# A change to a kernel

A Trainium2 kernel in raw Bass. Each change is traced through the code before it is run; then its result is given, and at the end why.

## The inputs

From the reference program:

~~~python
kernel_name = 'mk_gnn_ffn_d1_gnn_r8_44c12b'
~~~

The reference program's inputs, by name, type and shape:

~~~text
x: float32 [6250, 256]
src: int32 [106250]
dst: int32 [106250]
edge_type_400: int32 [106250]
L0_gnn_rel1: float32 [400, 256]
L0_gnn_W_in1: float32 [256, 256]
L0_gnn_W_out1: float32 [256, 256]
L0_gnn_W_loop1: float32 [256, 256]
L0_gnn_b1: float32 [256]
L0_gnn_rel2: float32 [400, 256]
L0_gnn_W_in2: float32 [256, 256]
L0_gnn_W_out2: float32 [256, 256]
L0_gnn_W_loop2: float32 [256, 256]
L0_gnn_b2: float32 [256]
L0_gnn_res: float32 [1]
L0_gnn_mu_w: float32 [256, 256]
L0_gnn_mu_b: float32 [256]
L0_ffn_Wr: float32 [256, 8]
L0_ffn_br: float32 [8]
L0_ffn_W1: float32 [8, 256, 512]
L0_ffn_b1: float32 [8, 512]
L0_ffn_W2: float32 [8, 512, 256]
L0_ffn_b2: float32 [8, 256]
L0_ffn_gamma: float32 [256]
L0_ffn_beta: float32 [256]
~~~

## The kernel

This version passes the check below. Parts that the changes do not touch are left out, as marked.

~~~python
from contextlib import ExitStack
import concourse.bass as bass
from concourse import mybir
ALU = mybir.AluOpType
# ... lines 5 to 10 stand in the diff
ds = bass.ds
P = 128
NODES, DIM = 6250, 256
DC = DIM // P
CHUNK = 2 * P
CHUNKS = -(-NODES // CHUNK)
NODES_PAD = CHUNKS * CHUNK
EDGES = 106250
HALF = EDGES // 2
GROUP = 4
RING = 16
GROUPS_IN_RING = RING // GROUP
TILES_HALF = -(-HALF // (P * RING)) * RING
TILES = 2 * TILES_HALF
GROUPS = TILES // GROUP
STEPS = TILES // RING
WIN = 64
HOT_ACT = 2
WINDOWS = -(-NODES // WIN)
ACC_W = NODES_PAD
assert NODES - 1 + WIN <= ACC_W
FAR = 16384
RELS = 400
TYPE_ROWS = GROUPS // 2
assert TYPE_ROWS <= P
# ... lines 36 to 42 stand in the diff
TOP = 2
EPS = 1e-5
DEEP = 4
BUFS = 4
CAPACITY = float(-(-NODES * 5 // (4 * EXPERTS)))
def wait_past(eng, sem, value):
    if not isinstance(value, int) or value > 0:
        eng.wait_ge(sem, value)
# ... lines 51 to 54 left out
def over_chunks(eng, *stages, ring=2, deep=None):
# ... lines 56 to 63 left out
    last = max(lag for lag, _ in stages)
# ... lines 65 to 72 left out
class Scope:
# ... lines 74 to 80 left out
    def sb(self, name, shape, dt=F32):
        return self.ctx.enter_context(self.nc.sbuf_tensor(f"{self.name}_{name}", shape, dt))
    def ps(self, name, shape, dt=F32):
        return self.ctx.enter_context(self.nc.psum_tensor(f"{self.name}_{name}", shape, dt))
    def sem(self, name):
        self.sems.append(self.nc.alloc_semaphore(f"{self.name}_{name}"))
        return self.sems[-1]
def rows_of(dram, c):
    return dram[ds(c * CHUNK, CHUNK), :].rearrange("(j p) d -> p j d", p=P)
def product(pe, out, a, b, first=True, last=True):
# ... lines 91 to 102 stand in the diff
        gmin = group_max[:, 0]
        gmax = group_max[:, 1]
        half_at = s.sb("half_at", [P, GROUPS])
        acc_at = s.sb("acc_at", [P, GROUPS])
        span = s.sb("span", [P, GROUPS])
# ... lines 108 to 110 left out
        e_t = s.sb("e_t", [P, BUFS, DC, CHUNK])
        stats = s.sb("stats", [P, BUFS, 2, 6])
        mv = s.sb("mv", [P, BUFS, 2, 2])
        rstd = s.sb("rstd", [P, BUFS, 2])
# ... lines 115 to 120 stand in the diff
        zeroed = s.sem("zeroed")
        chain = s.sem("chain")
        reduced = s.sem("reduced")
        x_in = [s.sem(f"x_in{b}") for b in range(BUFS)]
# ... lines 125 to 132 left out
        block = ctx.enter_context(nc.Block())
        @block.sync
        def _(sp):
            sp.dma_start(dst_i[:], dst_tiles).then_inc(dst_in, 16)
            sp.dma_start(types_i[0:TYPE_ROWS], types.rearrange("(p k) -> p k", p=TYPE_ROWS)).then_inc(types_in, 16)
            sp.dma_start(K["res"][:], res.partition_broadcast(P)).then_inc(res_in, 16)
            sp.dma_start(K["src"][:], src_tiles).then_inc(src_in, 16)
            def load(c, b, n):
                wait_past(sp, emb_done, c + 1 - BUFS)
                sp.dma_start(x_rows[:, b], rows_of(x, c)).then_inc(x_in[b], 16)
            def store(c, b, n):
                sp.wait_ge(emb_done, c + 1)
                sp.dma_start(rows_of(emb, c), e_rows[:, b]).then_inc(stored[b], 16)
                sp.wait_ge(copied, c + 1)
                sp.dma_start(emb_t[ds(c, 1)].rearrange("o p f -> p (o f)"),
                             e_t[:, b].rearrange("p k n -> p (k n)")).then_inc(stored[b], 16)
# ... lines 149 to 154 stand in the diff
        def _(pool):
            pool.memset(K["ident"][:], 0.0).then_inc(consts, 1)
            pool.memset(K["ones_r"][:].bitcast(F32), 1.0).then_inc(consts, 1)
# ... lines 158 to 170 stand in the diff
            pool.partition_all_reduce(group_max[:].rearrange("p h g -> p (h g)"),
                                      row_max[:].rearrange("p h g -> p (h g)"), P,
                                      bass.bass_isa.ReduceOp.max).then_inc(reduced, 1)
            def inverse_deviation(c, b, n):
                pool.wait_ge(mv_done, 2 * c + 2)
                wait_past(pool, emb_done, c + 1 - BUFS)
                pool.tensor_tensor(rstd[:, b], mv[:, b, :, 1], K["eps"][:], ALU.add).then_inc(rstd_done, 1)
                pool.wait_ge(rstd_done, 2 * c + 1)
                pool.tensor_tensor(rstd[:, b], rstd[:, b], K["minus_half"][:, 0:2], ALU.pow).then_inc(rstd_done, 1)
            over_chunks(pool, (0, inverse_deviation), ring=BUFS)
        @block.vector
        def _(dve):
            dve.wait_ge(dst_in, 16)
# ... lines 184 to 189 stand in the diff
                                     ALU.is_lt, ALU.mult).then_inc(chain, 1)
            dve.wait_ge(chain, 4)
            for h, v in enumerate((neg, real)):
                dve.tensor_reduce(row_max[:, h], v[:].rearrange("p (g t) -> p g t", t=GROUP), AX_X,
                                  ALU.max).then_inc(chain, 1)
# ... lines 195 to 202 left out
            def normalize(c, b, n):
# ... lines 204 to 206 left out
                for j in range(2):
                    ins = dve.tensor_scalar(e_rows[:, b, j], x_rows[:, b, j], mv[:, b, j, 0:1],
                                            rstd[:, b, j:j + 1], ALU.subtract, ALU.mult)
# ... lines 210 to 216 stand in the diff
                              gmin.unsqueeze(2).to_broadcast([P, GROUPS, GROUP]), ALU.add).then_inc(chain, 1)
            dve.tensor_tensor(acc_at[:], half_at[:], gmin, ALU.subtract).then_inc(chain, 1)
            dve.tensor_copy(K["half_at"][:], half_at[:]).then_inc(chain, 1)
            dve.wait_ge(chain, 10)
            dve.tensor_copy(K["acc_at"][:], acc_at[:]).then_inc(chain, 1)
# ... lines 222 to 235 stand in the diff
                for k in range(DC):
                    for j in range(2):
                        ins = pe.transpose(tr[b][:, k, j * P:(j + 1) * P],
                                           e_rows[:, b, j, k * P:(k + 1) * P], K["ident"][:])
                ins.then_inc(tr_done, 1)
            over_chunks(pe, (0, transpose), ring=BUFS)
        @block.scalar
        def _(act):
            def copy(c, b, n):
                act.wait_ge(tr_done, c + 1)
                wait_past(act, stored[b], 32 * n)
                act.copy(e_t[:, b], tr[b][:]).then_inc(copied, 1)
            def clear(c, b, n):
# ... lines 249 to 255 stand in the diff
        for lag, stage in stages:
            step = i + (q - lag) // GROUPS_IN_RING
            g = GROUPS_IN_RING * i + q - lag
            if not isinstance(g, int) or 0 <= g < GROUPS:
                stage(g, (q - lag) % GROUPS_IN_RING, step)
    apart = 2 if rolled else STEPS
    for i in range(apart):
        for q in range(GROUPS_IN_RING):
            turn(i, q)
    if rolled:
        with eng.Fori(apart, STEPS) as i:
            for q in range(GROUPS_IN_RING):
# ... lines 268 to 281 stand in the diff
        m_lo = s.sb("m_lo", [P, 2, GROUP, DIM], F32R)
        sel = s.sb("sel", [P, GROUPS_IN_RING, (GROUP + 1) * WIN], F32R)
        sums_sb = s.sb("sums_sb", [WIN, 2, DIM + 2])
        shifted = s.sb("shifted", [P, GROUP])
        win_base = s.sb("win_base", [P, 1])
        rg = [s.ps(f"rg{b}", [P, GROUP, DIM]) for b in range(2)]
        typ = [s.ps(f"typ{b}", [P, GROUP * P]) for b in range(2)]
# ... lines 289 to 297 stand in the diff
        hot_done = s.sem("hot_done")
        distances = s.sem("distances")
        hot_act = s.sem("hot_act")
# ... lines 301 to 312 left out
        win_selected = s.sem("win_selected")
        win_summed = s.sem("win_summed")
        win_added = s.sem("win_added")
# ... lines 316 to 326 stand in the diff
                    pool.indirect_dma_start(xg[:, GROUP * q + t, :], None, nodes,
                                            bass.IndirectOffsetOnAxis(ap=at, axis=0)).then_inc(gathered[q], 16)
            over_groups(pool, (0, gather))
        @block.scalar
# ... lines 331 to 338 stand in the diff
                wait_past(act, summed, g - 1)
                act.copy(m_hi[:, q % 2, :, 0:DIM], rg[q % 2][:]).then_inc(hi_done, 1)
            def distance(g, q, i):
                act.wait_ge(typ_done, g + 1)
                wait_past(act, rel_done, g - 1)
                for c in range(HOT_ACT):
                    act.activation(hot[:, q % 2, c], typ[q % 2][:], ACT.Abs,
                                   bias=K["minus_type"][:, c:c + 1]).then_inc(distances, 1)
            def one_hot(g, q, i):
                for c in range(HOT_ACT):
                    act.wait_ge(distances, HOT_ACT * g + c + 1)
                    ins = act.activation(hot[:, q % 2, c], hot[:, q % 2, c].bitcast(F32), ACT.Relu,
                                         bias=1.0, scale=-1.0)
                ins.then_inc(hot_act, 1)
# ... lines 353 to 357 left out
            with act.If(widest < WIN):
                over_groups(act, (0, distance), (2, high), (0, one_hot), (4, copy_sums))
            with act.Else():
# ... lines 361 to 384 stand in the diff
                dve.wait_ge(rel_done, g + 1)
                dve.tensor_tensor(rg[q % 2][:], xg[:, at, :], rg[q % 2][:], ALU.mult).then_inc(messages, 1)
            def low(g, q, i):
                dve.wait_ge(hi_done, g + 1)
                wait_past(dve, summed, g - 1)
                dve.tensor_tensor(m_lo[:, q % 2], rg[q % 2][:], m_hi[:, q % 2, :, 0:DIM].bitcast(F32),
                                  ALU.subtract).then_inc(lo_done, 1)
            def select(out, dst):
                return dve.tensor_tensor(out, K["node_iota"][:].unsqueeze(1).to_broadcast([P, GROUP, WIN]),
                                         dst.unsqueeze(2).to_broadcast([P, GROUP, WIN]), ALU.is_equal)
            def add(b, base, acc_at, added, counted):
                part = K["acc"][:, ds(acc_at, WIN), :]
                dve.tensor_tensor(part, part, sums_t[b][:, 0:DC, :].rearrange("p k n -> p n k"),
                                  ALU.add).then_inc(added, 1)
                if first:
                    part = K["deg"][:, ds(base, WIN)]
                    dve.tensor_tensor(part, part, sums_t[b][:, DC, :], ALU.add).then_inc(counted, 1)
            def short():
                def one_window(g, q, i):
                    wait_past(dve, summed, g + 1 - GROUPS_IN_RING)
                    select(sel[:, q, 0:GROUP * WIN].rearrange("p (t n) -> p t n", n=WIN),
                           K["dst_rel"][:, ds(GROUP * g, GROUP)]).then_inc(selected, 1)
                def add_window(g, q, i):
                    half_at = 0 if g < GROUPS // 2 else ACC_W
# ... lines 409 to 415 left out
            def long():
# ... lines 417 to 419 left out
                def pick_row(g, q, i):
                    if q % 2 == 0:
                        wait_past(dve, typ_done, g)
                        wait_past(dve, picked, 2 * i + q // 2)
                        dve.tensor_copy(pick[0:TYPE_ROWS], K["ident"][0:TYPE_ROWS, ds(2 * i + q // 2, 1)]
                                        .to_broadcast([TYPE_ROWS, P])).then_inc(picked, 1)
                def all_windows(g, q, i):
                    half_at = dve.value_load(K["half_at"][0:1, ds(g, 1)], min_val=0, max_val=ACC_W)
                    dve.memset(win_base[:], -float(WIN)).then_inc(win_step, 1)
                    with dve.Fori(0, WINDOWS) as w:
                        dve.wait_ge(win_step, g * (2 * WINDOWS + 1) + 2 * w + 1)
                        dve.tensor_scalar(win_base[:], win_base[:], float(WIN), None, ALU.add).then_inc(win_step, 1)
                        dve.wait_ge(win_step, g * (2 * WINDOWS + 1) + 2 * w + 2)
                        dve.tensor_scalar(shifted[:], K["dst"][:, ds(GROUP * g, GROUP)], win_base[:, 0:1], None,
                                          ALU.subtract).then_inc(win_step, 1)
                        dve.wait_ge(win_step, g * (2 * WINDOWS + 1) + 2 * w + 3)
                        select(sel[:, q, 0:GROUP * WIN].rearrange("p (t n) -> p t n", n=WIN), shifted[:]).then_inc(win_selected, 1)
                        dve.wait_ge(win_summed, g * WINDOWS + w + 1)
                        add(0, w * WIN, half_at + w * WIN, win_added, win_deg)
                over_groups(dve, (0, pick_row), (2, message), (0, one_hot), (2, low), (3, all_windows), rolled=True)
                dve.wait_ge(win_added, GROUPS * WINDOWS + 1)
            widest = dve.value_load(K["span"][0:1, 0:1], min_val=0, max_val=2 * FAR)
            with dve.If(widest < WIN):
                short()
            with dve.Else():
# ... lines 445 to 451 stand in the diff
                wait_past(pe, hot_act, g - 1)
                if isinstance(g, int):
                    row = K["ident_r"][0:TYPE_ROWS, g // 2:g // 2 + 1].to_broadcast([TYPE_ROWS, P])
                else:
                    pe.wait_ge(picked, 2 * i + q // 2 + 1)
                    row = pick[0:TYPE_ROWS, :]
                pe.matmul(typ[q % 2][:], row, K["typ"][0:TYPE_ROWS, q % 2 * GROUP * P:(q % 2 + 1) * GROUP * P],
                          start=True, stop=True).then_inc(typ_done, 1)
            def relation_rows(g, q, i):
# ... lines 461 to 471 stand in the diff
                    pe.wait_ge(selected, g + 1)
                    pe.wait_ge(lo_done, g + 1)
                    wait_past(pe, acc_added, g - 1)
                    if first:
                        wait_past(pe, deg_added, g - 1)
                    for t in range(GROUP):
                        lhs = sel[:, q, t * WIN:t * WIN + P]
                        pe.matmul(sums[q % 2][:], lhs, m_hi[:, q % 2, t, :], start=(t == 0), stop=False)
                        ins = pe.matmul(sums[q % 2][:, 0:DIM], lhs, m_lo[:, q % 2, t, :], start=False,
                                        stop=(t == GROUP - 1))
                    ins.then_inc(summed, 1)
                def turn_over(g, q, i):
                    pe.wait_ge(sums_copied, g + 1)
                    for k in range(DC):
                        ins = pe.transpose(sums_t[q % 2][:, k, :], sums_sb[:, q % 2, k * P:(k + 1) * P],
                                           K["ident"][0:WIN, 0:WIN])
                    if first:
                        ins = pe.transpose(sums_t[q % 2][:, DC, :],
                                           sums_sb[:, q % 2, DIM:DIM + 1].to_broadcast([WIN, P]),
                                           K["ident"][0:WIN, 0:WIN])
                    ins.then_inc(turned, 1)
                over_groups(pe, (0, spread_types), (1, relation_rows), (3, one_window), (4, turn_over))
            def long():
                def sum_window(q):
                    for k in range(DC):
                        for part in (m_hi, m_lo):
                            for t in range(GROUP):
                                ins = pe.matmul(sums_t[0][:, k, :], part[:, q % 2, t, k * P:(k + 1) * P],
                                                sel[:, q, t * WIN:(t + 1) * WIN], start=(part is m_hi and t == 0),
                                                stop=(part is m_lo and t == GROUP - 1))
                    if first:
                        for t in range(GROUP):
                            ins = pe.matmul(sums_t[0][:, DC, :], K["ones_r"][:], sel[:, q, t * WIN:(t + 1) * WIN],
# ... lines 505 to 522 left out
def phase_dense(nc, K, layer, prev_t, next_t, next_rows, W_in, W_out, W_loop, b, tail=None):
    first = layer == 0
    with ExitStack() as ctx:
# ... lines 526 to 530 left out
        rows = work[:, 1].rearrange("p b (j d) -> p b j d", j=2)
# ... lines 532 to 589 left out
        def part(k, c):
# ... lines 591 to 593 left out
        block = ctx.enter_context(nc.Block())
        def low_part(eng, h, c, b):
            eng.wait_ge(scaled_hi, 2 * c + h + 1)
            wait_past(eng, lin_done, c - 1)
            eng.tensor_tensor(scaled[1][:, b, h], sums(h, c).rearrange("p n k -> p k n"),
                              scaled[0][:, b, h].bitcast(F32), ALU.subtract).then_inc(scaled_lo[h], 1)
        @block.sync
        def _(sp):
# ... lines 602 to 611 left out
            def load(c, b, n, d, m):
                wait_past(sp, h_done, c + 1 - DEEP)
                sp.dma_start(prev[:, d].rearrange("p k n -> p (k n)"),
                             prev_t[ds(c, 1)].rearrange("o p f -> p (o f)")).then_inc(prev_in[d], 16)
# ... lines 616 to 623 left out
            def store_rows(c, b, n, d, m):
                sp.wait_ge(rows_done, c + 1)
                sp.dma_start(rows_of(next_rows, c), rows[:, b]).then_inc(rows_out[b], 16)
            def store_x2(c, b, n, d, m):
# ... lines 628 to 630 left out
                sp.dma_start(rows_of(xl_dram, c), rows[:, b]).then_inc(rows_out[b], 16)
# ... lines 632 to 642 left out
        def _(pool):
            def previous_low(c, b, n, d, m):
                pool.wait_ge(prev_hi, c + 1)
                wait_past(pool, lin_done, c - 1)
                pool.tensor_tensor(prev_parts[1][:, b], prev[:, d], prev_parts[0][:, b].bitcast(F32),
                                   ALU.subtract).then_inc(prev_lo, 1)
# ... lines 649 to 676 left out
        def _(dve):
# ... lines 678 to 693 left out
                dve.scalar_tensor_tensor(h_t[:, b], h_t[:, b], K["res"][:, 0:1], prev[:, d], ALU.mult,
                                         ALU.add).then_inc(h_done, 1)
# ... lines 696 to 705 left out
            def normalize(c, b, n, d, m):
# ... lines 707 to 709 left out
                for j in range(2):
                    ins = dve.tensor_scalar(rows[:, b, j], x2[:, b, j], mv[:, b, j, 0:1], rstd[:, b, j:j + 1],
# ... lines 712 to 725 left out
        def _(pe):
            pe.wait_ge(w_split, 2)
            def linear(c, b, n, d, m):
# ... lines 729 to 732 left out
                for o in range(DC):
# ... lines 734 to 737 left out
                    for h in range(2):
                        for k in range(DC):
                            ins = product(pe, lin[b][:, o, :], [v[:, h, k, cols] for v in w],
                                          [v[:, b, h, k] for v in scaled], False, h == 1 and k == DC - 1)
                ins.then_inc(lin_done, 1)
            def to_rows(c, b, n, d, m):
                pe.wait_ge(h_done, c + 1)
                wait_past(pe, rows_done, c - 1)
                for j in range(2):
                    for k in range(DC):
                        ins = pe.transpose(tr[b][:, j, k * P:(k + 1) * P], h_t[:, b, k, j * P:(j + 1) * P],
                                           K["ident"][:])
                ins.then_inc(tr_done, 1)
            def project(c, b, n, d, m):
                pe.wait_ge(h_lo, c + 1)
                wait_past(pe, x2_done, c - 1)
                for j in range(2):
                    for k in range(DC):
                        ins = product(pe, mu[b][:, j, :], [v[:, k, j * P:(j + 1) * P] for v in h_parts],
                                      [v[:, 3, k, :] for v in w], k == 0, k == DC - 1)
                ins.then_inc(mu_done, 1)
            def to_columns(c, b, n, d, m):
                pe.wait_ge(rows_done, c + 1)
                wait_past(pe, cols_hi, c - 1)
                for k in range(DC):
                    for j in range(2):
                        ins = pe.transpose(tr[b][:, k, j * P:(j + 1) * P], rows[:, b, j, k * P:(k + 1) * P],
# ... lines 765 to 771 left out
        def _(act):
# ... lines 773 to 826 left out
def phase_ffn(nc, K, x2_dram, xl_dram, W1, b1, W2, b2, gamma, beta, out):
    with ExitStack() as ctx:
        s = Scope(nc, ctx, "ffn")
        U = TOP * HC
        area = K["in_deg"][:]
        used = 0
        def carve(*shape, part):
# ... lines 834 to 837 left out
            at = part[:, used:used + size]
# ... lines 839 to 863 left out
        one = s.sb("one", [P, 8])
# ... lines 865 to 903 left out
        block = ctx.enter_context(nc.Block())
        @block.sync
        def _(sp):
            sp.dma_start(affine[:, 0], gamma.partition_broadcast(P)).then_inc(small_in, 16)
            sp.dma_start(affine[:, 1], beta.partition_broadcast(P)).then_inc(small_in, 16)
            sp.wait_ge(top_ready, 1)
            chosen = [sp.value_load(top_i[0:1, k:k + 1], min_val=0, max_val=EXPERTS - 1) for k in range(TOP)]
            for k, e in enumerate(chosen):
                sp.dma_start(w1_raw[:, k], W1[ds(e, 1)].rearrange("o (c p) f -> p (o c) f", p=P)).then_inc(w1_in[k], 16)
                sp.dma_start(b1_sb[:, k], b1[ds(e, 1)].rearrange("o (c p) -> p (o c)", p=P),
                             allow_slow_non_contiguous=True).then_inc(b1_in, 16)
            for k, e in enumerate(chosen):
                sp.dma_start(w2_raw[:, k], W2[ds(e, 1)].rearrange("o (c p) d -> p (o c) d", p=P)).then_inc(experts_in, 16)
                sp.dma_start(b2_sb[:, k], b2[ds(e, 1)].rearrange("o d -> (o d)").partition_broadcast(P)).then_inc(experts_in, 16)
            def load(c, b, n):
                wait_past(sp, o_done, c - 1)
                sp.dma_start(xl[:, b], rows_of(xl_dram, c)).then_inc(rows_in[b], 16)
                sp.dma_start(x2[:, b], rows_of(x2_dram, c)).then_inc(rows_in[b], 16)
            def store(c, b, n):
                sp.wait_ge(o_done, c + 1)
                sp.dma_start(rows_of(out, c), o[:, b]).then_inc(stored[b], 16)
            over_chunks(sp, (0, load), (2, store))
            for k in range(2):
                sp.wait_ge(stored[k], 16 * ((CHUNKS + 1 - k) // 2))
        @block.gpsimd
        def _(pool):
            pool.wait_ge(small_in, 32)
            pool.wait_ge(weighted, 4)
            def add_bias(c, b, n):
                pool.wait_ge(rows_in[b], 32 * (n + 1))
                pool.tensor_tensor(xl[:, b], xl[:, b], affine[:, 2].unsqueeze(1).to_broadcast([P, 2, DIM]),
                                   ALU.add).then_inc(biased, 1)
                pool.tensor_tensor(x2[:, b], x2[:, b], affine[:, 1].unsqueeze(1).to_broadcast([P, 2, DIM]),
                                   ALU.add).then_inc(biased, 1)
            def inverse_deviation(c, b, n):
                pool.wait_ge(mv_done, 2 * c + 2)
                wait_past(pool, z_done, 2 * c - 2)
                pool.tensor_tensor(rstd[:, b], mv[:, b, :, 1], K["eps"][:], ALU.add).then_inc(rstd_done, 1)
                pool.wait_ge(rstd_done, 2 * c + 1)
                pool.tensor_tensor(rstd[:, b], rstd[:, b], K["minus_half"][:, 0:2], ALU.pow).then_inc(rstd_done, 1)
            over_chunks(pool, (0, add_bias), (0, inverse_deviation))
        @block.vector
        def _(dve):
            links = 0
            def link(ins):
                nonlocal links
                links += 1
                ins.then_inc(routed, 1)
# ... lines 952 to 954 left out
            dve.tensor_copy(mean_b, mean[:].unsqueeze(2).to_broadcast([P, DC, P])).then_inc(mean_ready, 1)
            dve.wait_ge(logits_done, 1)
            link(dve.tensor_tensor(lg[:], route[:, 0:EXPERTS], K["br"][:], ALU.add))
            def softmax(turn):
                link(dve.tensor_reduce(one[:, 0:1], lg[:], AX_X, ALU.max))
                dve.tensor_scalar(lg[:], lg[:], one[:, 0:1], None, ALU.subtract).then_inc(shifted, 1)
# ... lines 961 to 972 left out
            dve.tensor_tensor(lg[:, 0:1], top[:, 1:2], top[:, 0:1], ALU.subtract).then_inc(shifted, 1)
# ... lines 974 to 977 left out
            for k in range(TOP):
                dve.wait_ge(w1_hi, k + 1)
                dve.tensor_tensor(w1[1][:, k], w1_raw[:, k], w1[0][:, k].bitcast(F32), ALU.subtract).then_inc(w1_lo, 1)
            dve.wait_ge(experts_in, 64)
            for k in range(TOP):
                dve.tensor_scalar(w2_raw[:, k], w2_raw[:, k], w_top[:, k:k + 1], None, ALU.mult).then_inc(weighted, 1)
            dve.tensor_scalar(affine[:, 2], b2_sb[:, 0], w_top[:, 0:1], None, ALU.mult).then_inc(weighted, 1)
            dve.wait_ge(weighted, 3)
            dve.scalar_tensor_tensor(affine[:, 2], b2_sb[:, 1], w_top[:, 1:2], affine[:, 2], ALU.mult,
                                     ALU.add).then_inc(weighted, 1)
            def w2_low(c, *place):
                if isinstance(c, int) and c == 0:
                    dve.wait_ge(w2_split, 1)
                    dve.tensor_tensor(w2[1], w2_raw, w2[0].bitcast(F32), ALU.subtract).then_inc(w2_split, 1)
            def low(half):
                def stage(c, b, n):
                    dve.wait_ge(hid_hi, 2 * c + half + 1)
                    at = slice(half * U // 2, (half + 1) * U // 2)
                    dve.tensor_tensor(hid[1][:, b, at], full[:, half], hid[0][:, b, at].bitcast(F32),
                                      ALU.subtract).then_inc(hid_lo, 1)
                return stage
            def moments(c, b, n):
                dve.wait_ge(down_done, c + 1)
                dve.wait_ge(biased, 2 * c + 2)
                dve.tensor_tensor(y[:, b], down[b][:], xl[:, b], ALU.add).then_inc(y_done, 1)
# ... lines 1003 to 1008 left out
            def finish(c, b, n):
                dve.wait_ge(rstd_done, 2 * c + 2)
                for j in range(2):
                    dve.tensor_scalar(y[:, b, j], y[:, b, j], mv[:, b, j, 0:1], rstd[:, b, j:j + 1],
                                      ALU.subtract, ALU.mult).then_inc(z_done, 1)
                dve.wait_ge(z_done, 2 * c + 2)
                dve.tensor_tensor(y[:, b], y[:, b], affine[:, 0].unsqueeze(1).to_broadcast([P, 2, DIM]),
                                  ALU.mult).then_inc(g_done, 1)
                dve.wait_ge(g_done, c + 1)
                wait_past(dve, stored[b], 16 * n)
                dve.tensor_tensor(o[:, b], y[:, b], x2[:, b], ALU.add).then_inc(o_done, 1)
            over_chunks(dve, (2, moments), (0, low(0)), (2, finish), (0, low(1)), (0, w2_low))
        @block.tensor
        def _(pe):
            pe.wait_ge(mean_ready, 1)
            for k in range(DC):
                ins = pe.matmul(route[:, 0:EXPERTS], mean_b[:, k], K["wr"][:, k], start=(k == 0), stop=(k == DC - 1))
            ins.then_inc(logits_done, 1)
            def widen(c, b, n):
                for u in range(U):
                    if isinstance(c, int) and c == 0 and u % HC == 0:
                        pe.wait_ge(w1_lo, u // HC + 1)
                    wait_past(pe, gelu_done, U * c + u - 3)
                    for k in range(DC):
                        ins = product(pe, up[u % 4][:, 0:CHUNK],
                                      [w[:, u // HC, k, (u % HC) * P:(u % HC + 1) * P] for w in w1],
                                      [K["ln_parts"][:, part, ds(c, 1), k].rearrange("p o n -> p (o n)") for part in range(2)],
                                      k == 0, k == DC - 1)
                    ins.then_inc(up_done, 1)
            def narrow(c, b, n):
                pe.wait_ge(hid_lo, 2 * c + 2)
                wait_past(pe, y_done, c - 1)
                if isinstance(c, int) and c == 0:
                    pe.wait_ge(w2_split, 2)
                for j in range(2):
                    for u in range(U):
                        ins = product(pe, down[b][:, j, :], [h[:, b, u, j * P:(j + 1) * P] for h in hid],
                                      [w[:, u // HC, u % HC] for w in w2],
                                      u == 0, u == U - 1)
                ins.then_inc(down_done, 1)
            over_chunks(pe, (0, widen), (1, narrow))
        @block.scalar
        def _(act):
            for turn in range(2):
                act.wait_ge(shifted, turn + 1)
                act.activation(ex[:], lg[:], ACT.Exp).then_inc(exp_done, 1)
            act.wait_ge(shifted, 3)
            act.activation(ex[:, 0:1], lg[:, 0:1], ACT.Exp).then_inc(exp_done, 1)
            for k in range(TOP):
                act.wait_ge(w1_in[k], 16)
                act.copy(w1[0][:, k], w1_raw[:, k]).then_inc(w1_hi, 1)
            act.wait_ge(b1_in, 16 * TOP)
            def w2_high(c, *place):
                if isinstance(c, int) and c == 0:
                    act.wait_ge(weighted, 2)
                    act.copy(w2[0], w2_raw).then_inc(w2_split, 1)
            def gelu(half):
                def stage(c, b, n):
                    wait_past(act, hid_lo, 2 * c + half - 1)
                    for v in range(U // 2):
                        u = half * U // 2 + v
                        act.wait_ge(up_done, U * c + u + 1)
                        act.activation(full[:, half, v], up[u % 4][:, 0:CHUNK], ACT.Gelu,
                                       bias=b1_sb[:, u // HC, u % HC:u % HC + 1]).then_inc(gelu_done, 1)
                return stage
            def high(half):
                def stage(c, b, n):
                    act.wait_ge(gelu_done, U * c + (half + 1) * U // 2)
                    wait_past(act, down_done, c - 1)
                    act.copy(hid[0][:, b, half * U // 2:(half + 1) * U // 2], full[:, half]).then_inc(hid_hi, 1)
                return stage
            over_chunks(act, (0, gelu(0)), (0, high(0)), (0, gelu(1)), (0, high(1)), (0, w2_high))
def build(nc, a, out):
    emb = nc.dram_tensor("emb", [NODES_PAD, DIM], F32, kind="Internal").ap()
# ... lines 1083 to 1088 stand in the diff
        K = {}
        def keep(name, shape, dt=F32):
            K[name] = ctx.enter_context(nc.sbuf_tensor(name, shape, dt))
        for name, shape, alias, alias_shape in (("acc", [P, 2 * ACC_W, DC], "ln_parts", [P, 2, CHUNKS, DC, CHUNK]),
                                                ("deg", [P, ACC_W], "in_deg", [P, ACC_W])):
            at = -(-nc.sbuf_base // 32) * 32
            keep(name, shape)
            K[alias] = nc.alloc_sbuf_tensor_at(alias, alias_shape, F32R, offset=at)
            assert nc.sbuf_base == at + 4 * shape[1] * (shape[2] if len(shape) == 3 else 1)
        keep("ident", [P, P])
        keep("ones_r", [P, P], F32R)
# ... lines 1100 to 1105 stand in the diff
        keep("node_iota", [P, WIN])
        keep("res", [P, 1])
        keep("node_sums", [P, DC, CHUNKS])
        with ExitStack() as edge_tables:
            for name, shape, dt in (("dst", [P, TILES], F32), ("dst_rel", [P, TILES], F32),
                                    ("acc_at", [P, GROUPS], I32),
# ... lines 1112 to 1122 stand in the diff
                    a["L0_gnn_b2"], (a["x"], a["L0_gnn_mu_w"], a["L0_gnn_mu_b"], x2, xl, a["L0_ffn_Wr"],
                                          a["L0_ffn_br"]))
        phase_ffn(nc, K, x2, xl, *(a["L0_ffn_" + n] for n in ("W1", "b1", "W2", "b2", "gamma", "beta")),
                  out)
def kernel(**inputs):
# ... lines 1128 to 1138 left out
    arrays["src"] = np.ascontiguousarray(by_tiles(arrays["src"], 0).T)
    arrays["edge_type_400"] = by_tiles(arrays["edge_type_400"], 0).reshape(-1)
    arrays["dst"] = np.ascontiguousarray(by_tiles(arrays["dst"], FAR).T)
# ... lines 1142 to 1150 left out
~~~

## The check

Each version is built for the chip and then run in the instruction-level simulator with its race detector on. The run must end, and the outputs must be finite and agree with the reference within bounds. A version can fail by a data race, a semaphore race, a deadlock, NaN or inf, wrong values, a read of memory that it has not written, or a refusal by the build. The simulator fills memory that was never written with NaN and refuses most reads of bytes that still belong to an earlier tile.

## Change 1, to the kernel above

~~~diff
--- before.py
+++ after.py
@@ -5,6 +5,7 @@
 ACT = mybir.ActivationFunctionType
 F32 = mybir.dt.float32
 I32 = mybir.dt.int32
+I16 = mybir.dt.int16
 U32 = mybir.dt.uint32
 F32R = mybir.dt.float32r
 AX_X = mybir.AxisListType.X
@@ -36,7 +37,10 @@
 FULL = RELS // P
 REST = RELS - FULL * P
 RCHUNKS = FULL + 1
-assert 0 < REST and 2 * REST <= P
+STRIPS = 2
+STRIP = P // STRIPS
+PART = GROUP * P // STRIPS
+assert 0 < 2 * REST <= 32 and REST & REST - 1 == 0
 HID = 512
 HC = HID // P
 EXPERTS = 8
@@ -91,12 +95,15 @@
     pe.matmul(out, a[1], b[0], start=first, stop=False)
     pe.matmul(out, a[0], b[1], start=False, stop=False)
     return pe.matmul(out, a[0], b[0], start=False, stop=last)
-def phase_setup(nc, K, x, dst_tiles, src_tiles, res, emb, emb_t, types):
+def phase_setup(nc, K, x, dst_tiles, src_tiles, res, emb, emb_t, types, types_16):
     with ExitStack() as ctx:
         s = Scope(nc, ctx, "set")
         dst_i = s.sb("dst_i", [P, TILES], I32)
         neg = s.sb("neg", [P, TILES])
         types_i = s.sb("types_i", [P, 2 * GROUP * P], I32)
+        types_h = s.sb("types_h", [P, 2 * GROUP * P], I16)
+        rows = s.sb("rows", [P, 4], I32)
+        no_type = s.sb("no_type", [P, 1])
         real = s.sb("real", [P, TILES])
         row_max = s.sb("row_max", [P, 2, GROUPS])
         group_max = s.sb("group_max", [P, 2, GROUPS])
@@ -115,6 +122,8 @@
         tr = [s.ps(f"tr{b}", [P, DC, CHUNK]) for b in range(BUFS)]
         dst_in = s.sem("dst_in")
         types_in = s.sem("types_in")
+        types_cast = s.sem("types_cast")
+        types_out = s.sem("types_out")
         res_in = s.sem("res_in")
         src_in = s.sem("src_in")
         consts = s.sem("consts")
@@ -149,6 +158,7 @@
             over_chunks(sp, (0, load), (3, store), ring=BUFS)
             sp.wait_ge(res_in, 16)
             sp.wait_ge(src_in, 16)
+            sp.wait_ge(types_out, 16 * STRIPS)
             for b in range(BUFS):
                 sp.wait_ge(stored[b], 32 * -(-(CHUNKS - b) // BUFS))
         @block.gpsimd
@@ -158,13 +168,14 @@
             pool.iota(K["type_of"][:], [[P, RCHUNKS]], base=0, channel_multiplier=1,
                       allow_small_or_imprecise_dtypes=True).then_inc(consts, 1)
             pool.memset(K["minus_half"][:], -0.5).then_inc(consts, 1)
+            pool.iota(rows[:, 0:1], [[0, 1]], base=0, channel_multiplier=1).then_inc(consts, 1)
             pool.memset(K["eps"][:], EPS).then_inc(consts, 1)
             pool.memset(K["zeros"][:], 0.0).then_inc(consts, 1)
             pool.iota(K["node_iota"][:], [[1, WIN]], base=0, channel_multiplier=0,
                       allow_small_or_imprecise_dtypes=True).then_inc(consts, 1)
             pool.iota(half_at[:], [[ACC_W, 2], [0, GROUPS // 2]], base=0, channel_multiplier=0,
                       allow_small_or_imprecise_dtypes=True).then_inc(consts, 1)
-            pool.wait_ge(consts, 8)
+            pool.wait_ge(consts, 9)
             pool.affine_select(out=K["ident"][:], in_=K["ident"][:], compare_op=ALU.not_equal, fill=1.0,
                                base=0, pattern=[[-1, P]], channel_multiplier=1).then_inc(consts, 1)
             pool.wait_ge(chain, 6)
@@ -184,6 +195,7 @@
             dve.tensor_copy(K["dst"][:], dst_i[:]).then_inc(chain, 1)
             dve.wait_ge(types_in, 16)
             dve.tensor_copy(K["typ"][0:TYPE_ROWS], types_i[0:TYPE_ROWS]).then_inc(chain, 1)
+            dve.tensor_copy(types_h[0:TYPE_ROWS], types_i[0:TYPE_ROWS]).then_inc(types_cast, 1)
             dve.wait_ge(chain, 1)
             dve.tensor_scalar(neg[:], K["dst"][:], -1.0, None, ALU.mult).then_inc(chain, 1)
             dve.scalar_tensor_tensor(real[:], K["dst"][:], float(FAR), K["dst"][:],
@@ -210,7 +222,7 @@
                 ins.then_inc(emb_done, 1)
             over_chunks(dve, (0, moments), (1, normalize), ring=BUFS)
             dve.wait_ge(reduced, 1)
-            dve.wait_ge(consts, 9)
+            dve.wait_ge(consts, 10)
             dve.tensor_tensor(span[:], gmax, gmin, ALU.add).then_inc(chain, 1)
             dve.tensor_tensor(K["dst_rel"][:].rearrange("p (g t) -> p g t", t=GROUP),
                               K["dst"][:].rearrange("p (g t) -> p g t", t=GROUP),
@@ -222,14 +234,21 @@
             dve.tensor_reduce(span_max[:], span[:], AX_X, ALU.max).then_inc(chain, 1)
             dve.wait_ge(chain, 12)
             dve.tensor_copy(K["span"][:], span_max[:]).then_inc(chain, 1)
-            dve.tensor_scalar(K["type_of"][32:64, FULL:], K["type_of"][32:64, FULL:], -32.0, None,
-                              ALU.add).then_inc(chain, 1)
-            dve.wait_ge(chain, 14)
+            dve.tensor_scalar(rows[:, 1:2], rows[:, 0:1], REST - 1, None, ALU.bitwise_and).then_inc(chain, 1)
+            dve.tensor_scalar(rows[:, 2:3], rows[:, 0:1], REST, None, ALU.bitwise_and).then_inc(chain, 1)
+            dve.tensor_scalar(rows[:, 3:4], rows[:, 0:1], 2 * REST, None, ALU.bitwise_and).then_inc(chain, 1)
+            dve.wait_ge(chain, 16)
+            dve.tensor_scalar(no_type[:], rows[:, 3:4], float(RELS), float(FULL * P), ALU.mult, ALU.add).then_inc(chain, 1)
+            dve.wait_ge(chain, 17)
+            dve.tensor_tensor(K["type_of"][:, FULL:], rows[:, 1:2], no_type[:], ALU.add).then_inc(chain, 1)
+            dve.tensor_scalar(K["is_low"][:], rows[:, 2:3], 1.0 / REST, None, ALU.mult).then_inc(chain, 1)
+            dve.tensor_scalar(K["is_high"][:], rows[:, 2:3], 0.0, None, ALU.is_equal).then_inc(chain, 1)
+            dve.wait_ge(chain, 20)
             dve.tensor_scalar(K["minus_type"][:], K["type_of"][:], -1.0, None, ALU.mult).then_inc(chain, 1)
             dve.tensor_copy(K["ident_r"][:], K["ident"][:]).then_inc(chain, 1)
         @block.tensor
         def _(pe):
-            pe.wait_ge(consts, 9)
+            pe.wait_ge(consts, 10)
             def transpose(c, b, n):
                 pe.wait_ge(emb_done, c + 1)
                 wait_past(pe, copied, c + 1 - BUFS)
@@ -249,7 +268,13 @@
                 for h in range(2):
                     act.copy(K["acc"][:, ds(h * ACC_W + c * CHUNK, CHUNK), :], K["zeros"][:]).then_inc(zeroed, 1)
                 act.copy(K["deg"][:, ds(c * CHUNK, CHUNK)], K["zeros"][:, :, 0]).then_inc(zeroed, 1)
-            act.wait_ge(consts, 8)
+            act.wait_ge(types_cast, 1)
+            for t in range(STRIPS):
+                act.dma_start(types_16[ds(t, 1)].rearrange("o (r k) -> r (o k)", r=TYPE_ROWS)
+                              .rearrange("r (h e) -> r h e", h=2),
+                              types_h[0:TYPE_ROWS].rearrange("r (h t e) -> r h t e", h=2, t=STRIPS)[:, :, t, :])\
+                   .then_inc(types_out, 16)
+            act.wait_ge(consts, 9)
             over_chunks(act, (0, copy), (0, clear), ring=BUFS)
 def over_groups(eng, *stages, rolled=False):
     def turn(i, q):
@@ -268,14 +293,16 @@
                 turn(i, q)
     for t in range(max(lag for lag, _ in stages)):
         turn(STEPS + t // GROUPS_IN_RING, t % GROUPS_IN_RING)
-def phase_edges(nc, K, layer, nodes, rel):
+def phase_edges(nc, K, layer, nodes, rel, types):
     first = layer == 0
     with ExitStack() as ctx:
         s = Scope(nc, ctx, f"edge{layer}")
         rel_hi = s.sb("rel_hi", [P, RCHUNKS, DIM], F32R)
         rel_lo = s.sb("rel_lo", [P, FULL, DIM], F32R)
         pick = s.sb("pick", [P, P], F32R)
-        hot = s.sb("hot", [P, 2, RCHUNKS, GROUP * P], F32R)
+        rest = s.sb("rest", [P, GROUPS_IN_RING // 2, 2, PART], I16)
+        hot = s.sb("hot", [P, 2, FULL, GROUP * P], F32R)
+        hot_rest = s.sb("hot_rest", [P, 2, PART], F32R)
         xg = s.sb("xg", [P, RING, DIM])
         rel_sb = xg[:, RING - RCHUNKS:RING, :]
         m_hi = s.sb("m_hi", [P, 2, GROUP, DIM + 2], F32R)
@@ -289,9 +316,9 @@
         small = [s.ps(f"small{b}", [P, 512]) for b in range(2)]
         sums = [v[:, 0:DIM + 2] for v in small]
         sums_t = [v[:, 512 - (DC + 1) * WIN:].rearrange("p (k n) -> p k n", n=WIN) for v in small]
-        rel_zero = s.sem("rel_zero")
         rel_in = s.sem("rel_in")
         rel_split = s.sem("rel_split")
+        rest_in = [s.sem(f"rest_in{b}") for b in range(2)]
         picked = s.sem("picked")
         typ_done = s.sem("typ_done")
         gathered = [s.sem(f"gathered{q}") for q in range(GROUPS_IN_RING)]
@@ -316,11 +343,20 @@
         win_deg = s.sem("win_deg")
         passed = s.sem("passed")
         block = ctx.enter_context(nc.Block())
+        @block.sync
+        def _(sp):
+            def load(g, q, i):
+                if q % 2 == 0:
+                    wait_past(sp, hot_done, g + 2 - GROUPS_IN_RING)
+                    sp.dma_start(rest[:, q // 2].rearrange("p a e -> p (a e)"),
+                                 types[:, ds(g * PART, 2 * PART)].unsqueeze(1).to_broadcast([STRIPS, STRIP, 2 * PART]))\
+                      .then_inc(rest_in[q // 2], 16)
+            over_groups(sp, (0, load))
         @block.gpsimd
         def _(pool):
             def gather(g, q, i):
                 if isinstance(g, int) and g == GROUPS_IN_RING - 1:
-                    pool.wait_ge(rel_split, 3)
+                    pool.wait_ge(rel_split, 5)
                 wait_past(pool, messages, g + 1 - GROUPS_IN_RING)
                 for t in range(GROUP):
                     at = K["src"][:, GROUP * g + t:GROUP * g + t + 1]
@@ -331,8 +367,7 @@
         def _(act):
             act.dma_start(rel_sb[:, 0:FULL, :], rel[0:FULL * P, :].rearrange("(c p) d -> p c d", p=P))\
                .then_inc(rel_in, 16)
-            act.wait_ge(rel_zero, 1)
-            for at in (0, 32):
+            for at in range(0, P, REST):
                 act.dma_start(rel_sb[at:at + REST, FULL, :], rel[FULL * P:RELS, :]).then_inc(rel_in, 16)
             def high(g, q, i):
                 act.wait_ge(messages, g + 1)
@@ -361,24 +396,30 @@
                 over_groups(act, (0, distance), (2, high), (0, one_hot), rolled=True)
         @block.vector
         def _(dve):
-            dve.memset(rel_sb[:, FULL, :], 0.0).then_inc(rel_zero, 1)
             dve.memset(sel[:].bitcast(F32), 0.0).then_inc(filled, 1)
             dve.memset(m_hi[:, :, :, DIM:].bitcast(F32), 0.0).then_inc(filled, 1)
             dve.wait_ge(filled, 2)
             dve.memset(m_hi[:, :, :, DIM:DIM + 1].bitcast(F32), 1.0).then_inc(filled, 1)
-            dve.wait_ge(rel_in, 48)
+            dve.wait_ge(rel_in, 16 * (1 + P // REST))
             dve.tensor_copy(rel_hi[:], rel_sb).then_inc(rel_split, 1)
             dve.wait_ge(rel_split, 1)
             dve.tensor_tensor(rel_lo[:], rel_sb[:, 0:FULL, :], rel_hi[:, 0:FULL, :].bitcast(F32),
                               ALU.subtract).then_inc(rel_split, 1)
-            dve.tensor_tensor(rel_hi[32:32 + REST, FULL, :], rel_sb[32:32 + REST, FULL, :],
-                              rel_hi[32:32 + REST, FULL, :].bitcast(F32), ALU.subtract).then_inc(rel_split, 1)
+            dve.wait_ge(rel_split, 2)
+            dve.tensor_tensor(rel_sb[:, 0, :], rel_sb[:, FULL, :], rel_hi[:, FULL, :].bitcast(F32),
+                              ALU.subtract).then_inc(rel_split, 1)
+            dve.wait_ge(rel_split, 3)
+            dve.tensor_scalar(rel_sb[:, 1, :], rel_sb[:, 0, :], K["is_low"][:], None, ALU.mult).then_inc(rel_split, 1)
+            dve.wait_ge(rel_split, 4)
+            dve.scalar_tensor_tensor(rel_hi[:, FULL, :], rel_hi[:, FULL, :].bitcast(F32), K["is_high"][:],
+                                     rel_sb[:, 1, :], ALU.mult, ALU.add).then_inc(rel_split, 1)
             def one_hot(g, q, i):
                 dve.wait_ge(distances, HOT_ACT * (g + 1))
-                for c in range(HOT_ACT, RCHUNKS):
-                    ins = dve.tensor_scalar(hot[:, q % 2, c], typ[q % 2][:], K["type_of"][:, c:c + 1], None,
-                                            ALU.is_equal)
-                ins.then_inc(hot_done, 1)
+                for c in range(HOT_ACT, FULL):
+                    dve.tensor_scalar(hot[:, q % 2, c], typ[q % 2][:], K["type_of"][:, c:c + 1], None, ALU.is_equal)
+                dve.wait_ge(rest_in[q // 2], 16 * (i + 1))
+                dve.tensor_scalar(hot_rest[:, q % 2], rest[:, q // 2, q % 2], K["type_of"][:, FULL:], None,
+                                  ALU.is_equal).then_inc(hot_done, 1)
             def message(g, q, i):
                 at = slice(GROUP * q, GROUP * (q + 1))
                 dve.wait_ge(gathered[q], 16 * GROUP * (i + 1))
@@ -445,7 +486,7 @@
                 long()
         @block.tensor
         def _(pe):
-            pe.wait_ge(rel_split, 3)
+            pe.wait_ge(rel_split, 5)
             pe.wait_ge(filled, 3)
             def spread_types(g, q, i):
                 wait_past(pe, hot_done, g - 1)
@@ -461,11 +502,16 @@
                 pe.wait_ge(hot_done, g + 1)
                 pe.wait_ge(hot_act, g + 1)
                 wait_past(pe, lo_done, g - 1)
-                for t in range(GROUP):
-                    for c in range(RCHUNKS):
-                        for part in (rel_hi, rel_lo) if c < FULL else (rel_hi,):
-                            ins = pe.matmul(rg[q % 2][:, t, :], hot[:, q % 2, c, t * P:(t + 1) * P], part[:, c, :],
-                                            start=(c == 0 and part is rel_hi), stop=(c == FULL))
+                for tiles in ((0, 2), (1, 3)):
+                    for h, t in enumerate(tiles):
+                        strip = slice(h * STRIP, (h + 1) * STRIP)
+                        pe.matmul(rg[q % 2][:, t, :], hot_rest[strip, q % 2, t % 2 * P:(t % 2 + 1) * P],
+                                  rel_hi[strip, FULL, :], start=True, stop=False)
+                    for t in tiles:
+                        for c in range(FULL):
+                            for part in (rel_hi, rel_lo):
+                                ins = pe.matmul(rg[q % 2][:, t, :], hot[:, q % 2, c, t * P:(t + 1) * P], part[:, c, :],
+                                                start=False, stop=(c == FULL - 1 and part is rel_lo))
                 ins.then_inc(rel_done, 1)
             def short():
                 def one_window(g, q, i):
@@ -1083,6 +1129,7 @@
     emb_t = nc.dram_tensor("emb_t", [CHUNKS, P, DC * CHUNK], F32, kind="Internal").ap()
     h = nc.dram_tensor("h", [NODES_PAD, DIM], F32, kind="Internal").ap()
     h_t = nc.dram_tensor("h_t", [CHUNKS, P, DC * CHUNK], F32, kind="Internal").ap()
+    types_16 = nc.dram_tensor("types_16", [STRIPS, GROUPS * PART], I16, kind="Internal").ap()
     x2 = nc.dram_tensor("x2", [NODES_PAD, DIM], F32, kind="Internal").ap()
     xl = nc.dram_tensor("xl", [NODES_PAD, DIM], F32, kind="Internal").ap()
     with ExitStack() as ctx:
@@ -1100,6 +1147,8 @@
         keep("ident_r", [P, P], F32R)
         keep("type_of", [P, RCHUNKS])
         keep("minus_type", [P, RCHUNKS])
+        keep("is_low", [P, 1])
+        keep("is_high", [P, 1])
         keep("minus_half", [P, 2])
         keep("eps", [P, 2])
         keep("zeros", [P, CHUNK, DC])
@@ -1112,11 +1161,11 @@
                                     ("half_at", [P, GROUPS], I32), ("span", [P, 1], I32),
                                     ("src", [P, TILES], I32), ("typ", [P, 2 * GROUP * P], F32R)):
                 K[name] = edge_tables.enter_context(nc.sbuf_tensor(name, shape, dt))
-            phase_setup(nc, K, a["x"], a["dst"], a["src"], a["L0_gnn_res"], emb, emb_t, a["edge_type_400"])
-            phase_edges(nc, K, 0, emb, a["L0_gnn_rel1"])
+            phase_setup(nc, K, a["x"], a["dst"], a["src"], a["L0_gnn_res"], emb, emb_t, a["edge_type_400"], types_16)
+            phase_edges(nc, K, 0, emb, a["L0_gnn_rel1"], types_16)
             phase_dense(nc, K, 0, emb_t, h_t, h, a["L0_gnn_W_in1"], a["L0_gnn_W_out1"], a["L0_gnn_W_loop1"],
                         a["L0_gnn_b1"])
-            phase_edges(nc, K, 1, h, a["L0_gnn_rel2"])
+            phase_edges(nc, K, 1, h, a["L0_gnn_rel2"], types_16)
         keep("wr", [P, DC, EXPERTS])
         keep("br", [P, EXPERTS])
         phase_dense(nc, K, 1, h_t, None, None, a["L0_gnn_W_in2"], a["L0_gnn_W_out2"], a["L0_gnn_W_loop2"],
~~~

### Trace

1. The hunks in order.
   - Constants: I16, STRIPS=2, STRIP=64, PART=256, and a new assert.
   - Setup buffers: types_h, rows, no_type. Setup semaphores: types_cast, types_out.
   - Setup SP gains a types_out wait. Pool gains an iota, so the consts thresholds move 8→9 and 9→10.
   - Setup DVE gains the int16 cast and a rebuilt chain tail from 14 to 20 that writes type_of, is_low and is_high.
   - Setup ACT gains two stores into DRAM types_16.
   - Edges buffers: rest, hot cut to FULL chunks, hot_rest. Semaphores: rel_zero removed, rest_in added.
   - Edges gain an SP loader. Rel loads become eight copies, rel_split runs to 5, one_hot and relation_rows are rewritten.
   - Build: DRAM types_16, is_low, is_high, new arguments.

2. Constants. HALF=53125 gives TILES_HALF=416, TILES=832, GROUPS=208, STEPS=52, TYPE_ROWS=104. FULL=3, REST=16, RCHUNKS=4. The assert needs 32<=32 and 16&15=0, which holds.

3. Are the consts totals right? Pool increments for ident, ones_r, type_of, minus_half, rows, eps, zeros, node_iota, half_at: nine. `pool.wait_ge(consts, 9)` precedes affine_select, the tenth. ACT at 9 therefore has zeros, and PE at 10 has ident. DVE reads rows and type_of after `dve.wait_ge(consts, 10)`. All increments come from Pool, and the tenth is gated on the first nine.

4. Does the chain count agree? dst 1, typ 2, neg 3, real 4, two reduces 6, span 7, dst_rel 8, acc_at 9, half_at 10, K acc_at 11, span_max 12, K span 13. The old type_of update was 14, matching the old wait. Now three masks reach 16, no_type 17, type_of/is_low/is_high 20. Each wait covers its inputs, and minus_type follows 20. The masks are int32 in and out with an int immediate; in raw-bit mode an immediate is a raw pattern, as the Trainium skill's page on DVE scalar operands says.

5. What values result? type_of[p,3] = (p&15) + 384 + 400*(p&32). Rows 0-31 and 64-95 match 384..399. Rows 32-63 and 96-127 hold at least 13184 and match nothing. is_low is 1 on rows 16-31, 48-63, 80-95, 112-127; is_high is the complement.

6. Is types_16 written correctly before it is read? Row r of types_h holds groups 2r and 2r+1 as (h, t, e) of 2×2×256. The store puts strip t at r*512+h*256+e, which is (2r+h)*256+e. Both APs are [104,2,256]. ACT waits `types_cast`, and SP waits 32 on types_out, the sum of both stores. Total size 104*512=53248=GROUPS*PART. Edges run in a later block.

7. Could the SP loader overwrite a slot in use? g=0 fills rest slot 0, g=2 slot 1, both with no wait. g=4 waits hot_done>=2, so groups 0 and 1 are finished. g=206 waits 204, covering groups 202 and 203. Each slot has its own semaphore with one DMA in flight, and the reader waits 16*(i+1): 16 at i=0, 832 at i=51. The skill's DMA page warns of two in-flight DMAs sharing a semaphore; that does not arise here.

8. Is the loader's shape sound? The destination is [128,512], the source [2,64,512] with a zero step of 64: 65536 elements each, in the same order, so partitions 0-63 get strip 0 and 64-127 strip 1. The destination keeps partitions in dim 0. The ranks differ. The Trainium skill does not say a builder insists on equal ranks, so this remains a residual build risk. The source repeats, which that DMA page permits.

9. Is rel_sb fully written with the memset gone? Eight loads at 0,16,...,112 cover all 128 rows of chunk FULL. The semaphore total is 16*9=144, which equals the wait 16*(1+8). No NaN rows remain.

10. Do the in-place rel steps race? rel_hi copy 1; rel_lo 2, gated by 1; chunk 0 of rel_sb is overwritten after 2, when rel_lo has read it; chunk 1 after 3; rel_hi FULL after 4. Result: high on is_high rows, low on is_low rows, both finite. The last one reads and writes the same elements in step. PE and the group-3 gather, whose xg slots 12-15 alias rel_sb, wait for 5.

11. Are hot and hot_rest protected on reuse? DVE waits distances>=2(g+1). ACT's distance waits rel_done>=g-1, hence the matmuls of g-2 are finished before DVE rewrites the same q%2 slot. hot chunk 2 is now the only DVE chunk; hot_rest follows on the same engine and carries hot_done. Comparing int16 data with an fp32 [P,1] scalar is legal by the operand conversion rule. typ is still freed by hot_done and hot_act.

12. Matmul pieces. h=0,t=0 uses hot_rest[0:64, 0:128], the first tile of strip 0. h=1,t=2 uses rows 64:128, columns 0:128: elements 256-383 of the group, tile 2. Tiles 1 and 3 use columns 128:256. Both operands start at 0 or 64, legal row positions, with K=64.

13. Can the two row tiles collide in PSUM? rg is 4 KiB: tiles 0 and 1 in one bank, 2 and 3 in the next. The skill's PSUM page says different row tiles must not enter one bank at once. Pair (0,2) uses two banks, and so does (1,3). The full 128-row matmuls share rows with both strips. At the switch, tile 2's final full matmul is followed by tile 1's strip, which shares its rows and writes the other bank.

14. Does a start flag lose a sum? Tile 1's start clears the bits of tile 0's bank, but tile 0's six full matmuls are already issued, and MATMULs complete in program order. Tile 0's data stays. Bits for tile 1 are set by its own strip write. stop lands on the last rel_lo, and rel_done on tile 3's final matmul.

15. Does it fit? Persistent: acc 102400, deg 25600, three 512 tables, zeros 2048, node_iota 256, node_sums 224, eight small ones at 32 including res minus none: type_of, minus_type, is_low, is_high, minus_half, eps, res are seven, 224. That gives 132288. Edge tables: 9984+832+832+32+4096=15776, sum 148064. Edges: 4096+3072+512+2048+12288+2048+16384+8256+8192+5120+2080+64=64160. Total 212224 against about 212,800, leaving about 600. hot shrank by 4096 and rest plus hot_rest add 4096, so growth is 64. Setup and dense have left-out lines; dense grows by 64 bytes only.

16. Correction to 15: "eight small ones" was miscounted; seven is right and the totals use seven.

17. Could the unconditional SP loader hang in the long branch? hot_done and rest_in progress the same in rolled form, with i carrying the step, so every load has a consumer. No cycle appears.

18. Weighing. No race, count error or wrong index was found. The riskiest new access is the pair of half-height matmuls into rg, closed by the order `((0, 2), (1, 3))`, which separates banks and finishes one tile before its bank neighbour starts. The remaining doubt is a builder refusal over the loader's differing ranks or the narrow space. The forecast is a pass.

Verdict before the run: it passes the check (chance of passing: 77 in 100).

### Result

The version passed the check. It also gave the right result on a Trainium2 chip.

## Why change 1 passed

A near version failed with a data race:

~~~text
PsumBankConflict: PSUM bank conflict (core 0): PE WRITE(edge0_rg0) and the earlier PE WRITE(edge0_rg0) both use PSUM bank 0, partitions 0-31, and nothing orders them: the earlier instruction is PE instruction #103 and engine PE is only synchronized with PE instructions through #101. PSUM collision: two Tensor Engine matmuls from different row tiles (stationary operands at SBUF partitions 0 and 32, tiling mode 32x128) write the same PSUM bank quadrant (partitions 0-127 and 0-127) without ordering. The PE array runs different row tiles of one tiling mode concurrently; on trn2 this is NRT error 1004 (PSUM_COLLISION) at 4 or more fp32 columns per matmul and silently wrong sums at 1-2 columns.
[cut]
~~~

From that version to this one (the hunks that bear on the fault; 10 others are left out):

~~~diff
--- before.py
+++ after.py
@@ -38,6 +38,8 @@
 REST = RELS - FULL * P
 RCHUNKS = FULL + 1
-STRIP = P // GROUP
-assert 0 < 2 * REST == STRIP
+STRIPS = 2
+STRIP = P // STRIPS
+PART = GROUP * P // STRIPS
+assert 0 < 2 * REST <= 32 and REST & REST - 1 == 0
 HID = 512
 HC = HID // P
@@ -495,8 +504,8 @@
                 wait_past(pe, lo_done, g - 1)
                 for tiles in ((0, 2), (1, 3)):
-                    for t in tiles:
-                        strip = slice(t * STRIP, (t + 1) * STRIP)
-                        pe.matmul(rg[q % 2][:, t, :], hot_rest[strip, q % 2, :], rel_hi[strip, FULL, :],
-                                  start=True, stop=False)
+                    for h, t in enumerate(tiles):
+                        strip = slice(h * STRIP, (h + 1) * STRIP)
+                        pe.matmul(rg[q % 2][:, t, :], hot_rest[strip, q % 2, t % 2 * P:(t % 2 + 1) * P],
+                                  rel_hi[strip, FULL, :], start=True, stop=False)
                     for t in tiles:
                         for c in range(FULL):
~~~

The place most likely to break is the half-height matmuls into `rg`. Each `rg` slot is 4 KiB: tiles 0 and 1 lie in one bank, tiles 2 and 3 in the next.

`for h, t in enumerate(tiles)` with `strip = slice(h * STRIP, (h + 1) * STRIP)` gives tiles 0 and 1 rows 0-63, and tiles 2 and 3 rows 64-127. Each bank therefore only ever receives partial-height matmuls from one row tile. `t % 2 * P` picks the tile's columns instead.

The near version used `slice(t * STRIP, (t + 1) * STRIP)` with 32-row strips. Tile 0 sat at partition 0 and tile 1 at partition 32, and both wrote bank 0. The message gives exactly those stationary partitions, `edge0_rg0`, bank 0 and mode 32x128. The earlier instruction, #103, is likely tile 0's strip and the later one tile 1's.

The loop `((0, 2), (1, 3))` and the full-height matmuls between stood there too, and the checker did not count them as ordering. The rule is in the message, and the Trainium skill's PSUM page agrees: different row tiles may not access one bank at the same time, and software must keep them apart.

The trace in hindsight. The forecast was right, but by a partly wrong cause. Step 12 came close to the deciding placement: it put tile 0 on rows 0-63 and tile 2 on rows 64-127, but gave only columns for tiles 1 and 3. It did not conclude that bank neighbours share a row tile.

Step 18 is false: the risk is "closed by the order `((0, 2), (1, 3))`". The near version had that same order and raced; `h * STRIP` closes it. Step 13 tested only the pairs and the switch from tile 2 to tile 1, not the two strips that write one bank.

The other counts hold on recount, including 212224 bytes and rel_in 144. The pass settles the doubts over the loader's differing ranks and the space.

To carry over. When partial-height matmuls are packed into a PSUM tile, list the stationary start partition of every one that writes each bank and check that they agree; issue order and full-height matmuls in between did not count as ordering here.
